# A change to a kernel

A Trainium2 kernel in raw Bass. Each change is traced through the code before it is run; then its result is given, and at the end why.

## The inputs

From the reference program:

~~~python
kernel_name = 'mk_xattn_ffn_d2_seqx_r4_a01c77'
~~~

The reference program's inputs, by name, type and shape:

~~~text
x: float32 [1, 2048, 256]
ctx_1024: float32 [1, 1601, 256]
mask_Bx1xSxS2_bk1: bool [1, 1, 2048, 1601]
L0_xattn_Wq: float32 [256, 256]
L0_xattn_bq: float32 [256]
L0_xattn_Wk: float32 [256, 256]
L0_xattn_bk: float32 [256]
L0_xattn_Wv: float32 [256, 256]
L0_xattn_bv: float32 [256]
L0_xattn_Wo: float32 [256, 256]
L0_xattn_bo: float32 [256]
L0_ffn_Wr: float32 [256, 8]
L0_ffn_br: float32 [8]
L0_ffn_W1: float32 [8, 256, 256]
L0_ffn_b1: float32 [8, 256]
L0_ffn_W2: float32 [8, 256, 256]
L0_ffn_b2: float32 [8, 256]
L1_xattn_Wq: float32 [256, 256]
L1_xattn_bq: float32 [256]
L1_xattn_Wk: float32 [256, 256]
L1_xattn_bk: float32 [256]
L1_xattn_Wv: float32 [256, 256]
L1_xattn_bv: float32 [256]
L1_xattn_Wo: float32 [256, 256]
L1_xattn_bo: float32 [256]
L1_ffn_Wm: float32 [256, 256]
L1_ffn_bm: float32 [256]
L1_ffn_expert_emb: float32 [32, 16]
L1_ffn_W1: float32 [16, 32, 128]
L1_ffn_b1: float32 [16, 128]
L1_ffn_W2: float32 [16, 128, 32]
L1_ffn_b2: float32 [16, 32]
L1_ffn_Wo: float32 [256, 256]
L1_ffn_bo: float32 [256]
~~~

## The kernel

This version passes the check below. Parts that the changes do not touch are left out, as marked.

~~~python
import concourse.bass as bass
from concourse import mybir
from contextlib import ExitStack
FP32 = mybir.dt.float32
BF16 = mybir.dt.bfloat16
U8 = mybir.dt.uint8
I32 = mybir.dt.int32
U32 = mybir.dt.uint32
ALU = mybir.AluOpType
ACT = mybir.ActivationFunctionType
AXIS = mybir.AxisListType
P = 128
T = 2048
D = 256
DC = D // P
S = 1601
H = 16
DH = D // H
TB = 512
NB = T // TB
# ... lines 21 to 25 left out
HU = 4
QUADS = H // HU
UNITS = QUADS * NB
QSLOTS = 3
FIRST = (0, 4 * DH)
# ... lines 31 to 43 left out
class Chain:
    def __init__(self, eng, sem):
        self.eng, self.sem, self.base, self.n = eng, sem, 0, 0
    def at(self, base):
# ... lines 48 to 68 left out
def place_shared(nc, ctx):
    m = Shared()
    def sb(name, shape, dt):
        return ctx.enter_context(nc.sbuf_tensor(name, shape, dt))
# ... lines 73 to 81 left out
    m.gates = sb("gates", [P, NT], FP32)
# ... lines 83 to 120 left out
def normalize(nc, m, dve, link, xb, xn, stats, mv, rstd, stats_ready, rstd_ready, at):
# ... lines 122 to 129 left out
    dve.wait_ge(rstd_ready, at + 1)
# ... lines 131 to 134 left out
def root(nc, pool, m, mv, ve, rstd, stats_ready, ve_ready, rstd_ready, at):
    hold(pool, stats_ready, at + 1, m.passed)
    nc.gpsimd.tensor_scalar(ve[:], mv[:, :, 1], EPS, None, ALU.add).then_inc(ve_ready, 1)
    pool.wait_ge(ve_ready, at + 1)
    nc.gpsimd.tensor_tensor(rstd[:], ve[:], m.minus_half[:, 0:mv.shape[1]], ALU.pow).then_inc(rstd_ready, 1)
OUT = 16 * 3 * DC
def store_parts(eng, d, kind, layer, parts, cols, n, out):
    for k in range(DC):
        rows = slice(k * 3 * P, (k + 1) * 3 * P)
        first, other = (d[kind + part][layer][rows, cols].rearrange("(p g) c -> p g c", g=3) for part in ("_first", "_other"))
        two = parts[:, 0:1, k, 0:n].to_broadcast([P, 2, n]) if kind == "q" else parts[:, 1:3, k, 0:n]
        eng.dma_start(first[:, 0:2, :], two).then_inc(out, 16)
        one = 1 if kind == "q" else 2
        eng.dma_start(first[:, 2:3, :], parts[:, one:one + 1, k, 0:n]).then_inc(out, 16)
# ... lines 149 to 151 left out
def prepare(nc, m, d, mask, fast):
    with ExitStack() as ctx:
        def sb(name, shape, dt):
            return ctx.enter_context(nc.sbuf_tensor("a_" + name, shape, dt))
# ... lines 156 to 196 left out
        def turns(eng, body):
            assert NB == SFULL + 1 and KT == SFULL * TT + 1
# ... lines 199 to 202 left out
        def _(sp):
# ... lines 204 to 206 left out
            def load(i, last):
# ... lines 208 to 216 left out
            def store(i, cols):
                for s, kind, l in ((K0, "k", 0), (K1, "k", 1), (Q, "q", 0)):
                    n = TB if s == Q else cols
                    hold(sp, split_done[s], i + 1, m.passed)
                    store_parts(sp, d, kind, l, parts[s], bass.ds(i * TB, n), n, parts_out[s])
# ... lines 222 to 225 left out
            load(0, False)
# ... lines 227 to 241 left out
            for buf in m.q:
                for par in range(2):
                    at = FIRST[par] + 3 * DH
                    sp.dma_start(buf[at:at + 1, 2 * par:2 * par + 2, :],
                                 m.one_rows[0:1, 0:TB].unsqueeze(1).to_broadcast([1, 2, TB])).then_inc(m.fast_ones, 16)
            with sp.Fori(0, SFULL - 1) as i:
                load(i + 1, False)
                store(i, TB)
            load(SFULL, True)
            store(SFULL - 1, TB)
            store(SFULL, KLAST)
            for s in range(3):
                sp.wait_ge(parts_out[s], OUT * (NB + 1))
# ... lines 255 to 260 left out
        def _(pool):
# ... lines 262 to 265 left out
            def body(i, tiles, rows):
                pool.dma_start(mraw[:, bass.ds(i * TT, TT), :],
                               m_rows[bass.ds(i * TB, TB), :].rearrange("(j p) s -> p j s", p=P)).then_inc(m_in, 16)
                root(nc, pool, m, mv, ve, rstd, stats_ready, ve_ready, rstd_ready, i)
# ... lines 270 to 272 left out
        def _(act):
# ... lines 274 to 283 left out
            def copy_v(i, l, tiles, rows):
                act.wait_ge(v_done, i * 2 + (l + 1))
                v = pC[:].rearrange("p k (j d) -> p (k j) d", d=D)
                half = -(-tiles // 2)
                for j in range(0, tiles, half):
                    ins = nc.scalar.copy(m.v[l][0:rows, bass.ds(i * TT + j, half), :], v[0:rows, j:j + half, :])
                ins.then_inc(v_copied, 1)
            def cast(i, first):
                act.wait_ge(m_in, 16 * (i + 1))
                for j in (first, first + 1):
# ... lines 294 to 316 left out
        def _(dve):
# ... lines 318 to 332 left out
            def body(i, tiles, rows):
                cols = tiles * P if tiles > 1 else rows
                link.at(i * LINKS)
# ... lines 336 to 344 left out
            dve.wait_ge(split_done[Q], NB)
# ... lines 346 to 349 left out
            link.at(NB * LINKS)
# ... lines 351 to 364 left out
        def _(pe):
# ... lines 366 to 385 left out
            def project(s, src, cols):
                for k in range(DC):
                    for c in range(DC):
                        last = nc.tensor.matmul(pP[s][:, k, 0:cols], weight[s][:, c, k * P:k * P + P],
                                                src[:, c, 0:cols], start=c == 0, stop=c == DC - 1)
                last.then_inc(proj[s], 1)
# ... lines 392 to 398 left out
            def body(i, tiles, rows):
# ... lines 400 to 409 left out
                project(K0, cT, cols)
                values(0, tiles, rows)
                pe.wait_ge(xT_ready, i + 1)
                project(K1, cT, cols)
                project(Q, xT, TB)
# ... lines 415 to 417 left out
            for s in (K0, K1):
                pe.wait_ge(kf_ready[s], NB)
# ... lines 420 to 426 left out
            pe.wait_ge(kf_ready[Q], NB)
            pe.wait_ge(bv_ready, 1)
            for l, wo in enumerate((m.wo0, m.wo1)):
                for c in range(DC):
                    last = nc.tensor.matmul(pX[:, 0, l * D:(l + 1) * D], bv_wide[:, l, c, :], wo[:, c, :],
                                            start=c == 0, stop=c == DC - 1)
            last.then_inc(bv_made, 1)
class PairNorm:
# ... lines 435 to 462 left out
    def gpsimd(t, pool, p):
        root(t.nc, pool, t.m, t.mv, t.ve, t.rstd, t.stats_ready, t.ve_ready, t.rstd_ready, p)
# ... lines 465 to 469 left out
OPENING = (("fetch", 5800), ("invert", 700), ("keep", 3200), ("load", 6500))
class Opening:
# ... lines 472 to 476 left out
    def gpsimd(t, pool, j, name):
        rows = slice(j * H, (j + 1) * H)
        if name == "fetch":
            sums = t.d["sums"].rearrange("(n u r) (a c) -> u r n a c", u=2, r=DH, a=P // H)[1, 0, rows]
            pool.dma_start(t.sums[j][:], sums).then_inc(t.sums_in, 16)
        elif name == "keep":
            pool.wait_ge(t.inverted, j + 1)
            pool.dma_start(t.d["inverses"].rearrange("n (a c) -> n a c", a=P // H)[rows], t.sums[j][:]).then_inc(t.inv_out, 16)
        elif name == "load":
            pool.wait_ge(t.inv_out, 16 * (j + 1))
            load_quotient(pool, t.d, j, t.m.work[2 * j], t.m.work[2 * j + 1], t.x_in)
    def vector(t, dve, j, name):
        if name == "invert":
# ... lines 490 to 493 left out
def load_quotient(eng, d, j, num, inv, sem):
    src = d["sums"].rearrange("(j h u r) c -> j u h r c", h=H, j=NB, u=2)[j, 0]
# ... lines 496 to 505 left out
def router(nc, m, d, causal):
    with ExitStack() as ctx:
        def sb(name, shape, dt=FP32):
            return ctx.enter_context(nc.sbuf_tensor("r_" + name, shape, dt))
# ... lines 510 to 512 left out
        blocks = range(NB)
# ... lines 514 to 538 left out
        logits, lT_ready, l_ready, lowered, expd = sem("logits"), sem("lT_ready"), sem("l_ready"), sem("lowered"), sem("expd")
        picked, summed, counted, slotted = sem("picked"), sem("summed"), sem("counted"), sem("slotted")
        consts, own, zeroed, scattered = sem("consts"), sem("own"), sem("zeroed"), sem("scattered")
        top, den, gate, best, pos, off, drop, keep, fs = range(9)
# ... lines 543 to 545 left out
        def _(sp):
# ... lines 547 to 549 left out
            rest = slice(OPENED * H, NB * H)
# ... lines 551 to 571 left out
        def _(pool):
# ... lines 573 to 576 left out
            def scale(i):
                root(nc, pool, m, mv[i], ve[i], rstd[i], stats_ready, ve_ready, rstd_ready, i)
# ... lines 579 to 595 left out
        def _(act):
# ... lines 597 to 600 left out
            for i in blocks:
# ... lines 602 to 604 left out
                if i == NB - 1:
                    exponential(0)
                act.wait_ge(logits, i + 1)
# ... lines 608 to 610 left out
        def _(dve):
            link = Chain(dve, own)
            V = nc.vector
            def divide(i):
# ... lines 615 to 631 left out
            def norm(i):
# ... lines 633 to 637 left out
            def choose(p):
# ... lines 639 to 662 left out
                link(V.reciprocal(c[:, gate, :], c[:, den, :]))
            def send(p):
# ... lines 665 to 670 left out
                V.tensor_scalar(c[:, keep, :], c[:, pos, :], float(CAP), None, ALU.is_lt)
                link(V.tensor_tensor(c[:, fs, :], c[:, pos, :], c[:, off, :], ALU.add))
                link(V.tensor_tensor(m.slots[:, p * PT:(p + 1) * PT], c[:, fs, :], c[:, drop, :], ALU.add))
                V.tensor_tensor(m.gates[:, p * PT:(p + 1) * PT], c[:, gate, :], c[:, keep, :], ALU.mult)
                for j in range(PT):
                    V.tensor_scalar(rows[:, p * PT + j, :], rows[:, p * PT + j, :], c[:, gate, j:j + 1], None, ALU.mult
                                    ).then_inc(slotted, 1)
            divide(0)
            divide(1)
# ... lines 680 to 687 left out
            norm(0)
            add(1)
            divide(2)
            norm(1)
            divide(3)
            add(2)
            norm(2)
            add(3)
            norm(3)
            choose(0)
            send(0)
            choose(1)
            send(1)
        @block.tensor
        def _(pe):
            def project(i):
                pe.wait_ge(divided, i + 1)
                wait(pe, added, i - 1)
                to = pa[i % 2][:].rearrange("p k (j d) -> p (k j) d", d=D)
                for j in range(TT):
                    for c in range(DC):
                        last = nc.tensor.matmul(to[:, j, :], num[i][:, c, j * P:(j + 1) * P], m.wo0[:, c, :],
                                                start=c == 0, stop=c == DC - 1)
                last.then_inc(projected, 1)
# ... lines 712 to 718 left out
            def route(i):
# ... lines 720 to 723 left out
                last.then_inc(logits, 1)
            def turn_logits(i):
                pe.wait_ge(lT_ready, i + 1)
                if i == NB - 1:
# ... lines 728 to 743 left out
            project(0)
            project(1)
            turn(0)
            project(2)
# ... lines 748 to 750 left out
            project(3)
# ... lines 752 to 759 left out
            pe.wait_ge(added, NB)
            count(0)
            count(1)
def experts(nc, m, d):
    with ExitStack() as ctx:
        def sb(name, shape, dt):
            return ctx.enter_context(nc.sbuf_tensor("f_" + name, shape, dt))
# ... lines 767 to 876 left out
def gather(nc, m, d, causal):
    with ExitStack() as ctx:
        def sb(name, shape, dt=FP32):
            return ctx.enter_context(nc.sbuf_tensor("g_" + name, shape, dt))
        def sem(name):
            return m.semaphore(nc, "g_" + name)
        norm = PairNorm(nc, ctx, m, "g_")
# ... lines 884 to 892 left out
        eo_in = [sem(f"eo_in{p}") for p in range(NB // 2)]
# ... lines 894 to 898 left out
        def _(sp):
# ... lines 900 to 905 left out
            with sp.Fori(0, NB // 2) as p:
# ... lines 907 to 909 left out
            for b in range(2):
                sp.wait_ge(parts_out[b], OUT * (NB // 2 + 1))
# ... lines 912 to 914 left out
        def _(pool):
            for p in range(NB // 2):
# ... lines 917 to 922 left out
            for p in range(NB // 2):
                norm.gpsimd(pool, p)
        @block.scalar
        def _(act):
            act.wait_ge(w_in, 16)
            with act.Fori(0, NB // 2) as p:
# ... lines 929 to 937 left out
        def _(dve):
            link = Chain(dve, own)
            V = nc.vector
            LINKS = 2 + PairNorm.LINKS + 3 * 2
            for p in range(NB // 2):
                V.memset(eo[:, p * 2 * TT:(p + 1) * 2 * TT, :], 0.0).then_inc(cleared, 1)
            for p in range(NB // 2):
                link.at(p * LINKS)
                dve.wait_ge(eo_in[p], 16 * 2 * TT)
                ready = []
                for b in range(2):
                    for j in range(TT):
                        n = (p * 2 + b) * TT + j
                        x = m.x[:, n, :]
                        ins = V.scalar_tensor_tensor(out=x, in0=eo[:, n, :], scalar=m.gates[:, n:n + 1], in1=x,
                                                     op0=ALU.mult, op1=ALU.add)
                    ready.append(link.mark(ins))
                norm.vector(dve, link, p, ready, xn)
                marks = []
                for b in range(2):
                    dve.wait_ge(kf_ready, p * 2 + b + 1)
                    dve.wait_ge(parts_out[b], OUT * (p + 1))
                    marks.append(link.mark(V.tensor_copy(parts[b][:, 0], kf[b][:])))
                    link.wait(marks[-1])
                    marks.append(link.mark(V.tensor_tensor(rest[:], kf[b][:], parts[b][:, 0], ALU.subtract)))
                    link.wait(marks[-1])
                    marks.append(link.mark(V.tensor_copy(parts[b][:, 1], rest[:])))
                    link.wait(marks[-1])
                    V.tensor_tensor(parts[b][:, 2], rest[:], parts[b][:, 1], ALU.subtract).then_inc(split_done, 1)
            assert link.n == LINKS, link.n
        @block.tensor
        def _(pe):
            with pe.Fori(0, NB // 2) as p:
                for b in range(2):
                    pe.wait_ge(norm.xn_ready, p * 2 + b + 1)
                    turn_block(nc, m, pa[b], xn, b).then_inc(turned, 1)
                for b in range(2):
                    pe.wait_ge(xT_ready, p * 2 + b + 1)
                    for k in range(DC):
                        for c in range(DC):
                            last = nc.tensor.matmul(pq[b][:, k, :], m.wq1[:, c, k * P:(k + 1) * P], xT[b][:, c, :],
                                                    start=c == 0, stop=c == DC - 1)
                    last.then_inc(proj, 1)
CLOSED_IN_ATTENTION = 3
GATES = 19
ON_DVE = (0, 1, 4, 9, 13)
LOWEST = 3e38
POOL_STEPS = ("fetch", "keep", "load", "divide", "root", "norm", "send") + tuple(
    f"gate{n}" for n in range(GATES) if n not in ON_DVE)
ACT_EMPTIES = ("turn0", "turn1", "hidden0", "hidden1", "gates")
COMPARES = (2, 6, 7, 11, 15)
CHAIN = (("fetch", 5800), ("invert", 700), ("keep", 3200), ("load", 6500), ("divide", 2900), ("out0", 970), ("out1", 970),
         ("stats0", 760), ("stats1", 760), ("mean", 420), ("root", 1900), ("norm", 5600), ("turn0", 1000), ("turn1", 1000),
         ("hidden0", 1850), ("hidden1", 1850), ("logits", 1950), ("exp", 620)
         ) + tuple((f"gate{n}", 760 if n in ON_DVE else 1600 if n in COMPARES else 1350) for n in range(GATES)
                   ) + (("gates", 1000), ("send", 800))
EMPTYING = {"logits": 1450}
def group_steps(groups):
    steps = [[] for _ in range(groups)]
    def put(j, **at):
        for name, g in at.items():
            steps[g].append((j, name))
# ... lines 1000 to 1008 stand in the diff
    PARTS = {"out0": 2, "out1": 2, "turn0": 2, "turn1": 2, "hidden0": 2, "hidden1": 2, "logits": 4, "gates": 2}
    G = TT * HM
    HC = HM // DC
    CONSTS = 1 + E2
    WEIGHTS = 2 + HC
    TOP, DEN, BEST = range(3)
    OWN = 3 + GATES - 1
    def __init__(t, nc, ctx, m, d, hw):
        def sb(name, shape, dt=FP32):
            return ctx.enter_context(nc.sbuf_tensor("w_" + name, shape, dt))
        def sem(name):
            return nc.alloc_semaphore("w_" + name)
        t.nc, t.m, t.d, t.hw = nc, m, d, hw
        t.sums = sb("sums", [P, H * TB // P])
        t.num, t.inv = m.work[0], m.work[1]
        t.xT = t.inv
        t.xn = as_rows(m.work[2])
        t.wm, t.bm = sb("wm", [P, DC, D]), sb("bm", [P, DC])
        t.emb, t.rank = sb("emb", [P, t.HC * E2]), sb("rank", [P, t.G, E2])
        t.stats, t.mv = sb("stats", [P, TT, 6]), sb("mv", [P, TT, 2])
        t.ve, t.rstd = sb("ve", [P, TT]), sb("rstd", [P, TT])
        t.l, t.w = (m.work[3][:, n, :].rearrange("p (g e) -> p g e", e=E2) for n in range(2))
        t.key, t.first, t.off = (sb(n, [P, t.G, E2]) for n in ("key", "first", "off"))
        t.col = sb("col", [P, 3, t.G])
        t.wT = sb("wT", [P, TB])
        t.consts, t.w_in, t.own = sem("consts"), sem("w_in"), sem("own")
        t.sums_in, t.inverted, t.inv_out, t.x_in = sem("sums_in"), sem("inverted"), sem("inv_out"), sem("x_in")
        t.divided, t.biased = sem("divided"), sem("biased")
        t.made, t.taken = sem("made"), sem("taken")
        t.stats_ready, t.ve_ready, t.rstd_ready, t.xn_ready = (
            sem("stats_ready"), sem("ve_ready"), sem("rstd_ready"), sem("xn_ready"))
        t.expd, t.weighed, t.stored = sem("expd"), sem("weighed"), sem("stored")
    def weights(t, sp, u):
        nc, d = t.nc, t.d
        if u == 0:
            sp.dma_start(t.wm[:], d["L1_ffn_Wm"].rearrange("(k p) n -> p k n", p=P)).then_inc(t.w_in, 16)
        elif u == 1:
            with nc.allow_non_contiguous_dma(reason="a bias as a column"):
                sp.dma_start(t.bm[:], d["L1_ffn_bm"].rearrange("(k p) -> p k", p=P)).then_inc(t.w_in, 16)
        elif u == 2:
            sp.wait_ge(t.consts, t.CONSTS)
            for a in range(t.HC):
                sp.dma_start(t.emb[a * HD:(a + 1) * HD, a * E2:(a + 1) * E2], d["L1_ffn_expert_emb"]
                             ).then_inc(t.w_in, 16)
    def constants(t, pool):
        t.nc.gpsimd.memset(t.emb[:], 0.0).then_inc(t.consts, 1)
        for e in range(E2):
            t.nc.gpsimd.memset(t.rank[:, :, e], float(E2 - e)).then_inc(t.consts, 1)
    def x_tile(t, j, n):
        return t.m.x[:, j * TT + n, :]
    def gpsimd(t, pool, j, name):
        nc, d = t.nc, t.d
        rows = slice(j * H, (j + 1) * H)
        if name == "fetch":
            sums = d["sums"].rearrange("(n u r) (a c) -> u r n a c", u=2, r=DH, a=P // H)[1, 0, rows]
            pool.dma_start(t.sums[:], sums).then_inc(t.sums_in, 16)
            if j == 0:
                hold(pool, t.w_in, 16 * t.WEIGHTS, t.m.passed)
            x = t.m.x[:, j * TT:(j + 1) * TT, :]
            nc.gpsimd.tensor_tensor(x, x, t.m.bo[:, 1, :].unsqueeze(1).to_broadcast([P, TT, D]), ALU.add).then_inc(t.biased, 1)
        elif name == "keep":
            pool.wait_ge(t.inverted, j + 1)
            pool.dma_start(d["inverses"].rearrange("n (a c) -> n a c", a=P // H)[rows], t.sums[:]).then_inc(t.inv_out, 16)
        elif name == "load":
# ... lines 1073 to 1075 left out
            src = d["sums"].rearrange("(j h u r) c -> j u h r c", h=H, j=NB, u=2)[j, 0]
# ... lines 1077 to 1081 left out
        elif name == "divide":
            hold(pool, t.x_in, 16 * 2 * DC * (j + 1), t.m.passed)
            nc.gpsimd.tensor_tensor(t.num[:], t.num[:], t.inv[:], ALU.mult).then_inc(t.divided, 1)
        elif name.startswith("gate") and name in POOL_STEPS:
            t.pick(pool, j, int(name[4:]))
        elif name == "root":
            root(nc, pool, t.m, t.mv, t.ve, t.rstd, t.stats_ready, t.ve_ready, t.rstd_ready, j)
        elif name == "norm":
# ... lines 1090 to 1094 left out
        elif name == "send":
            pool.wait_ge(t.taken, 8 * j + 8)
            pool.dma_start(d["w_t"][j * P:(j + 1) * P, :], t.wT[:]).then_inc(t.stored, 16)
    def scalar(t, act, j, name, of=None):
        copy = t.nc.scalar.copy
        if name == "exp":
# ... lines 1101 to 1105 left out
        if n < 4:
            copy(t.xT[:, n - 2, :], of).then_inc(t.taken, 1)
        elif n < 6:
            t.nc.scalar.activation(t.hw.h[:, j, n - 4, :], of, ACT.Identity, bias=t.bm[:, n - 4:n - 3]
                                   ).then_inc(t.taken, 1)
        else:
            if j:
                act.wait_ge(t.stored, 16 * j)
            copy(t.wT[:], of).then_inc(t.taken, 1)
    def tensor(t, pe, j, name, to, parts=None):
        nc, n = t.nc, Closing.HALVES[name]
        parts = range(Closing.PARTS[name]) if parts is None else parts
# ... lines 1118 to 1130 left out
        for k in parts:
            if n < 2:
                at = (2 * n + k) * P
                for c in range(DC):
                    last = nc.tensor.matmul(to[:, k * D:(k + 1) * D], t.num[:, c, at:at + P], t.m.wo1[:, c, :],
# ... lines 1136 to 1142 left out
            elif n == 6:
                for c in range(DC):
                    at = (k * HM + c * t.HC) * E2
                    last = nc.tensor.matmul(to[:, at:at + t.HC * E2], t.hw.h[:, j, c, k * P:(k + 1) * P], t.emb[:],
# ... lines 1147 to 1151 left out
        if Closing.PARTS[name] - 1 in parts:
# ... lines 1153 to 1155 left out
    def take(t, dve, j, name, of):
        V, n = t.nc.vector, Closing.HALVES[name]
        dve.wait_ge(t.made, 8 * j + n + 1)
        if n < 2:
# ... lines 1160 to 1162 left out
            ins = V.tensor_tensor(x, x, of, ALU.add)
        elif n < 4:
            ins = V.tensor_copy(t.xT[:, n - 2, :], of)
        elif n < 6:
            ins = V.tensor_scalar(t.hw.h[:, j, n - 4, :], of, t.bm[:, n - 4:n - 3], None, ALU.add)
        elif n == 6:
            logits = of.rearrange("p (g e) -> p g e", e=E2)
            V.tensor_reduce(t.col[:, t.TOP, :], logits, AXIS.X, ALU.max).then_inc(t.own, 1)
            dve.wait_ge(t.own, t.OWN * j + 3)
            ins = V.tensor_tensor(t.l[:], logits, t.wide(t.TOP), ALU.subtract)
        else:
            if j:
                dve.wait_ge(t.stored, 16 * j)
            ins = V.tensor_copy(t.wT[:], of)
        ins.then_inc(t.taken, 1)
    def vector(t, dve, j, name):
        V = t.nc.vector
        if name == "invert":
            dve.wait_ge(t.sums_in, 16 * (j + 1))
            V.reciprocal(t.sums[:], t.sums[:]).then_inc(t.inverted, 1)
        elif name in ("stats0", "stats1"):
            half = int(name[-1])
            dve.wait_ge(t.taken, 8 * j + half + 1)
            for n in (2 * half, 2 * half + 1):
                ins = V.bn_stats(t.stats[:, n, :], t.x_tile(j, n))
            ins.then_inc(t.own, 1)
        elif name == "mean":
# ... lines 1190 to 1193 left out
        elif name.startswith("gate") and name not in POOL_STEPS and name != "gates":
# ... lines 1195 to 1209 left out
    def pick(t, pool, j, n):
# ... lines 1211 to 1218 left out
        elif n == 6:
            ins = eng.tensor_scalar(t.first[:], t.off[:], 0.0, None, ALU.is_equal)
# ... lines 1221 to 1228 left out
        elif n == 16:
            ins = eng.tensor_tensor(t.first[:], t.first[:], t.off[:], ALU.add)
        elif n == 17:
            ins = eng.tensor_tensor(t.first[:], t.first[:], t.w[:], ALU.mult)
        else:
            ins = eng.tensor_tensor(t.w[:], t.first[:], t.wide(t.DEN), ALU.mult)
        ins.then_inc(t.weighed if n == GATES - 1 else t.own, 1)
class Path:
    def __init__(self, name, kts, pbufs, kslots, causal=False, row=False, masked=False, tails=(), steps=()):
# ... lines 1238 to 1241 left out
        self.units = [(a, j) for j in range(NB) for a in range(QUADS)]
# ... lines 1243 to 1265 left out
        at = 0
        for e in range(-1, self.first_chunk[-1]):
            if e >= 0:
                self.ring_of_chunk.append(at)
                at += 1
            for u, n in self.early if e < 0 else self.slots[e]:
                if n == len(self.pieces[u]):
                    self.ring_of_neg[u] = at
                    at += 1
# ... lines 1275 to 1283 left out
    def plan(self):
# ... lines 1285 to 1293 left out
        while c < len(chunks) or w < len(tiles) or p < len(pieces):
            choice = []
            while x < len(chain):
                j, name, ns = chain[x]
                if name == "fetch" and clear is None:
# ... lines 1299 to 1305 left out
                elif name == "exp":
# ... lines 1307 to 1315 left out
                if name == "send" or x == len(chain) or chain[x][0] != j:
# ... lines 1317 to 1319 left out
            if p < len(pieces):
                u, n = pieces[p]
                at = pe
                older = [v for v in range(u) if self.turn[v] <= self.turn[u] - self.kslots]
                for v in ([u - QSLOTS] if u >= QSLOTS else []) + older[-1:]:
                    at = max(at, end[v] + 6000) if v in end else None
                    if at is None:
                        break
                if at is not None and n == len(self.pieces[u]):
                    choice.append((max(at, dve + 1000, ring[-RING] + 200 if len(ring) >= RING else 0), 0))
                elif at is not None:
                    choice.append((max(at, taken[-2] + 140 if len(taken) > 1 else 0), 0))
# ... lines 1332 to 1341 left out
            if what < 0:
# ... lines 1343 to 1348 left out
                else:
                    dve = clear = max(dve, pe + 100) + EMPTYING.get(name, 730)
                taken.append(clear)
            elif what == 0:
# ... lines 1353 to 1360 left out
                else:
                    t, _, _, first, last = self.pieces[u][n]
                    pe += (last - first) * 0.417 + (230 if self.diagonal(u, t, last) else 0)
                    dve = max(dve, pe + 100) + 2 * (last - first) * 1.03 + 75
# ... lines 1365 to 1391 left out
def load_heads(eng, to, stacks, path, a, cols, pad, sem):
    first, other = stacks
    for par in range(2):
# ... lines 1395 to 1397 left out
        eng.dma_start(to[FIRST[par]:FIRST[par] + 3 * DH, 2 * par:2 * par + 2, 0:cols.stop - cols.start],
                      first.rearrange("(n r) c -> r n c", r=3 * DH)[:, h:h + HU - 1:2, cols]).then_inc(sem, 16)
# ... lines 1400 to 1415 left out
def attend(nc, m, d, layer, paths, mask=None, tail=None, hw=None):
    with ExitStack() as ctx:
        def sb(name, shape, dt):
            return ctx.enter_context(nc.sbuf_tensor(f"t{layer}_" + name, shape, dt))
# ... lines 1420 to 1436 left out
        class Sems:
            def __init__(s, name):
# ... lines 1439 to 1447 left out
                s.piece = sem("piece")
# ... lines 1449 to 1476 left out
        def _(sp):
            def run(path, s):
# ... lines 1479 to 1485 left out
                def store(u):
                    a, j = path.units[u]
                    sp.wait_ge(s.copied, u + 1)
                    row = (j * QUADS + a) * P
                    sp.dma_start(d["sums"][row:row + P, :], osb[u % 2][:]).then_inc(s.stored[u % 2], 16)
                if path.row:
                    for b in range(path.kslots):
                        for par in range(2):
                            at = FIRST[par] + 3 * DH
                            sp.dma_start(k[b][at:at + 1, 2 * par:2 * par + 2, :],
                                         m.mask_row[at:at + 1, :].unsqueeze(1).to_broadcast([1, 2, S - CF])
# ... lines 1497 to 1504 left out
                for u in range(UNITS):
# ... lines 1506 to 1513 left out
                    if u:
                        store(u - 1)
                    if u + 1 < UNITS:
                        neg(u + 1)
                    if hw:
                        tail.weights(sp, u)
                    if hw and u >= QUADS:
                        hw.load(nc, d, sp, u - QUADS)
                store(UNITS - 1)
# ... lines 1523 to 1526 left out
        def _(pool):
            def run(path, s):
# ... lines 1529 to 1531 left out
                def values(l):
# ... lines 1533 to 1535 left out
                    at = slice(a * HU * DH, (a + 1) * HU * DH)
                    lo, hi = path.kts[0], KT - 1
                    nc.gpsimd.tensor_copy(vo[l % 2][:, lo:hi, :, 0:DH],
                                          m.v[layer][:, lo:hi, at].rearrange("p k (h r) -> p k h r", r=DH)
                                          ).then_inc(s.v_in, 1)
                    nc.gpsimd.tensor_copy(vo[l % 2][0:KLAST, hi, :, 0:DH],
                                          m.v[layer][0:KLAST, hi, at].rearrange("p (h r) -> p h r", r=DH)
                                          ).then_inc(s.v_in, 1)
                values(0)
                for u in range(UNITS):
                    new = (u == 0 or path.turn[u] != path.turn[u - 1]) and path.turn[u] + 1 < path.turns
                    if hw and u == 1:
                        tail.constants(pool)
                    for i, kt in enumerate(path.keys[u]):
                        if new and i == 3:
                            values(path.turn[u] + 1)
                        for e in range(path.first_chunk[u] + HU * i, path.first_chunk[u] + HU * (i + 1)):
                            for j, name in path.slots[e]:
                                if name == "fetch":
# ... lines 1555 to 1564 left out
                if not hw:
# ... lines 1566 to 1568 left out
        def _(act):
            def run(path, s):
# ... lines 1571 to 1592 left out
                for u in range(UNITS):
                    for i in range(len(path.keys[u])):
                        for h in range(HU):
                            e = path.first_chunk[u] + HU * i + h
                            exponential(u, i, h)
                            for of, n in path.slots[e]:
                                if n == "exp":
                                    tail.scalar(act, of, n)
                                elif n in ACT_EMPTIES:
                                    tail.scalar(act, of, n, mx[path.use_of[of, n] % 2][:, 0, :])
                                elif isinstance(n, str):
                                    pass
                                elif n == len(path.pieces[of]):
                                    copy_shift(of)
                            for of, n in path.due[e]:
                                if n == len(path.keys[of]) - 1:
                                    copy_sums(of)
            choose(act, run)
        @block.vector
        def _(dve):
            def run(path, s):
                link = Chain(dve, s.own)
                def piece(u, n):
                    g = path.use_of[u, n]
                    t, part, pair, c, end = path.pieces[u][n]
                    dve.wait_ge(s.piece, path.first_piece[u] + n + 1)
                    nc.vector.tensor_reduce(part_max[:, :, pair, t, part], mx[g % 2][:, :, 0:end - c],
                                            AXIS.X, ALU.max).then_inc(s.taken, 1)
                def negate(u):
# ... lines 1622 to 1624 left out
                    link.at(u * 3)
# ... lines 1626 to 1633 left out
                def take(u, n):
                    if n < len(path.pieces[u]):
                        piece(u, n)
# ... lines 1637 to 1646 left out
                for u in range(UNITS):
                    if path.masked and u % QUADS == 0:
                        turn_mask(u)
                    for e in range(path.first_chunk[u], path.first_chunk[u + 1]):
                        for of, n in path.slots[e]:
                            if n in Closing.HALVES and n not in ACT_EMPTIES:
                                tail.take(dve, of, n, mx[path.use_of[of, n] % 2][:, 0, :])
                            elif isinstance(n, str):
                                tail.vector(dve, of, n)
                            else:
                                take(of, n)
            choose(dve, run)
        @block.tensor
        def _(pe):
            def run(path, s):
# ... lines 1662 to 1676 left out
                def score(u, i, h):
                    kt, c = path.keys[u][i], path.start(u, i)
                    rows, r = keys_of(kt), path.ring_of_chunk[path.first_chunk[u] + HU * i + h]
                    at = kt * P - path.c0
# ... lines 1681 to 1685 left out
                    last = nc.tensor.matmul(ps, k[path.turn[u] % path.kslots][whole, h, at:at + rows],
# ... lines 1687 to 1711 left out
                def bank_free(g):
                    if g >= 2:
                        of, n = path.uses[g - 2]
                        if n in Closing.HALVES:
                            pe.wait_ge(tail.taken, 8 * of + Closing.HALVES[n] + 1)
                        else:
                            pe.wait_ge(s.taken, path.first_piece[of] + n + 1)
                def piece(u, n):
# ... lines 1720 to 1743 left out
                        if diag:
                            last = nc.tensor.matmul(mx[g % 2][:, par, tile * P - c:end - c], m.neg_big[:],
                                                    m.late_key_q[:, 0:end - tile * P], start=False, stop=True)
                    last.then_inc(s.piece, 1)
                for u, n in path.early:
                    piece(u, n)
                for u in range(UNITS):
                    if path.masked and u % QUADS == 0:
                        turn_mask(u)
                    for i in range(len(path.keys[u])):
                        for h in range(HU):
                            score(u, i, h)
                            e = path.first_chunk[u] + HU * i + h
                            for of, n in path.due[e]:
                                weigh(of, n)
                            for of, n in path.slots[e]:
                                if n in Closing.HALVES:
                                    g = path.use_of[of, n]
                                    bank_free(g)
                                    tail.tensor(pe, of, n, mx[g % 2][:, 0, :])
                                elif not isinstance(n, str):
                                    piece(of, n)
            choose(pe, run)
class HeadWeights:
    LOADS = 4 + 1 + 4 + 1 + 1 + 1
    def __init__(t, nc, ctx, m):
        def sb(name, shape):
            return ctx.enter_context(nc.sbuf_tensor("x_" + name, shape, FP32))
        t.h = sb("h", [P, NB, DC, TB])
        t.w1 = sb("w1", [P, E2, F2])
        t.w2 = sb("w2", [F2, E2, HD])
        t.b1 = sb("b1", [F2, E2])
        t.b2 = sb("b2", [P, E2])
        t.wo = sb("wo", [P, DC, D])
        t.bo = sb("bo", [P, D])
        t.w_in = nc.alloc_semaphore("x_w_in")
    def load(t, nc, d, eng, n):
        if n < 4:
            eng.dma_start(t.w1[n * HD:(n + 1) * HD, :, :], d["L1_ffn_W1"].rearrange("e k f -> k e f")).then_inc(t.w_in, 16)
        elif n < 8:
            with nc.allow_non_contiguous_dma(reason="biases as columns"):
                eng.dma_start(t.b2[(n - 4) * HD:(n - 3) * HD, :], d["L1_ffn_b2"].rearrange("e f -> f e")).then_inc(t.w_in, 16)
        elif n == 8:
            with nc.allow_non_contiguous_dma(reason="biases as columns"):
                eng.dma_start(t.b1[:], d["L1_ffn_b1"].rearrange("e f -> f e")).then_inc(t.w_in, 16)
        elif n == 9:
            eng.dma_start(t.w2[:], d["L1_ffn_W2"].rearrange("e f o -> f e o")).then_inc(t.w_in, 16)
        elif n == 10:
            eng.dma_start(t.wo[:], d["L1_ffn_Wo"].rearrange("(k p) n -> p k n", p=P)).then_inc(t.w_in, 16)
        elif n == 11:
            eng.dma_start(t.bo[:], d["L1_ffn_bo"].rearrange("(a n) -> a n", a=1).to_broadcast([P, D])).then_inc(t.w_in, 16)
def head_experts(nc, m, d, hw, tail):
    with ExitStack() as ctx:
        def sb(name, shape):
            return ctx.enter_context(nc.sbuf_tensor("x_" + name, shape, FP32))
        def sem(name):
            return m.semaphore(nc, "x_" + name)
        HC = HM // DC
        RING = 3
        HB = 4
# ... lines 1804 to 1809 stand in the diff
        weighed_ = [sb(f"we{n}", [P, TB]) for n in range(2)]
        acc = [[sb(f"acc{b}{c}", [P, TB]) for c in range(DC)] for b in range(2)]
        pu = [ctx.enter_context(nc.psum_tensor(f"x_pu{n}", [F2, 2 * TB], FP32)) for n in range(RING)]
        pe_ = ctx.enter_context(nc.psum_tensor("x_pe", [P, TB], FP32))
        po = ctx.enter_context(nc.psum_tensor("x_po", [P, 2 * D], FP32))
        up, active, down, taken, summed = sem("up"), sem("active"), sem("down"), sem("taken"), sem("summed")
        projected, added, biased, out_done = sem("projected"), sem("added"), sem("biased"), sem("out_done")
# ... lines 1817 to 1822 stand in the diff
        def sums_by(i, c):
            return (i * DC + c + 1) * (E2 - 1)
        def tiles(i, piece):
            return slice(i * TT + piece * 2, i * TT + piece * 2 + 2)
        @block.sync
        def _(sp):
            def gates(i, c):
                for k in range(CHUNKS):
                    if i:
                        sp.wait_ge(taken, ((i - 1) * DC + c) * E2 + (k + 1) * CHUNK)
                    for a in range(HC):
                        row = i * P + (c * HC + a) * E2 + k * CHUNK
                        src = d["w_t"][row:row + CHUNK, :].rearrange("(o e) c -> o (e c)", o=1)
                        sp.dma_start(wb[c][a * HD:(a + 1) * HD, k * CHUNK:(k + 1) * CHUNK, :].rearrange("p e c -> p (e c)"),
                                     src.to_broadcast([HD, CHUNK * TB])).then_inc(gates_in[c][k], 16)
            def store(i):
                for piece in range(PIECES):
                    sp.wait_ge(added, i * PIECES + piece + 1)
                    row = (i * TT + piece * 2) * P
                    sp.dma_start(d["out_rows"][row:row + 2 * P, :].rearrange("(j p) d -> p j d", p=P),
                                 m.x[:, tiles(i, piece), :]).then_inc(out_done, 16)
# ... lines 1844 to 1853 stand in the diff
            def bias(i):
                x = m.x[:, i * TT:(i + 1) * TT, :]
                nc.gpsimd.tensor_tensor(x, x, hw.bo[:].unsqueeze(1).to_broadcast([P, TT, D]), ALU.add).then_inc(biased, 1)
            pool.wait_ge(hw.w_in, 16 * hw.LOADS)
            for g in range(GROUPS_):
                for j, name in steps[g]:
                    tail.gpsimd(pool, j, name)
                if g in bias_at:
                    pool.wait_ge(tail.xn_ready, bias_at.index(g) + 1)
                    bias(bias_at.index(g))
        @block.scalar
        def _(act):
            act.wait_ge(hw.w_in, 16 * hw.LOADS)
            for g in range(GROUPS_):
                _, _, e = place(g)
                for half in range(2):
                    n = 2 * g + half
                    act.wait_ge(up, g + 1)
                    if g >= 2:
                        act.wait_ge(down, g - 1)
                    nc.scalar.activation(hm[n % HB][:], pu[n % RING][:], ACT.Gelu, bias=hw.b1[:, e:e + 1]
                                         ).then_inc(active, 1)
                for j, name in steps[g]:
                    if name == "exp":
                        tail.scalar(act, j, name)
        @block.vector
        def _(dve):
            V = nc.vector
            dve.wait_ge(hw.w_in, 16 * hw.LOADS)
            def result(i, piece):
                dve.wait_ge(biased, i + 1)
                dve.wait_ge(projected, i * PIECES + piece + 1)
                x = m.x[:, tiles(i, piece), :].rearrange("p j d -> p (j d)")
                V.tensor_tensor(x, x, po[:], ALU.add).then_inc(added, 1)
            for g in range(GROUPS_):
                i, c, e = place(g)
                to = acc[i % 2][c]
                dve.wait_ge(down, g + 1)
                if e % CHUNK == 0:
                    dve.wait_ge(gates_in[c][e // CHUNK], (i + 1) * (16 * HC))
                if e == 0 and i >= 2:
                    dve.wait_ge(projected, (i - 1) * PIECES)
                V.scalar_tensor_tensor(out=weighed_[e % 2][:] if e else to[:], in0=pe_[:], scalar=hw.b2[:, e:e + 1],
                                       in1=wb[c][:, e, :], op0=ALU.add, op1=ALU.mult).then_inc(taken, 1)
                if e:
                    dve.wait_ge(taken, g + 1)
# ... lines 1900 to 1907 stand in the diff
                    else:
                        tail.vector(dve, j, name)
            for piece in range(PIECES):
                result(NB - 1, piece)
        @block.tensor
        def _(pe):
            pe.wait_ge(hw.w_in, 16 * hw.LOADS)
            def raise_(g):
                i, c, e = place(g)
                if g:
                    pe.wait_ge(active, 2 * g - 1)
                for a in range(HC):
                    to = pu[(2 * g + a // 2) % RING][:, a % 2 * TB:(a % 2 + 1) * TB]
                    last = nc.tensor.matmul(to, hw.w1[a * HD:(a + 1) * HD, e, :], hw.h[a * HD:(a + 1) * HD, i, c, :],
                                            start=True, stop=True)
                last.then_inc(up, 1)
            def lower(g):
                _, _, e = place(g)
                pe.wait_ge(active, 2 * g + 2)
                if g:
                    pe.wait_ge(taken, g)
                for a in range(HC):
                    last = nc.tensor.matmul(pe_[a * HD:(a + 1) * HD, :], hw.w2[:, e, :],
# ... lines 1931 to 1946 stand in the diff
                i, c, e = place(g)
# ... lines 1948 to 1958 stand in the diff
                        if part >= 0:
                            if part == 0:
                                wait(pe, added, done)
                                pe.wait_ge(tail.taken, 8 * j + Closing.HALVES[name])
# ... lines 1963 to 1971 stand in the diff
            ("slots_in", (T, D), FP32), ("slots_out", (T, D), FP32))
def program(nc, d, out):
    d = dict(d)
    for name, shape, dt in _SCRATCH:
        d[name] = nc.dram_tensor(name, shape, dt, kind="Internal").ap()
    for n in _STACKS:
        d[n] = [d[n + "0"], d[n + "1"]]
    d["x_rows"] = d["x"].rearrange("a t d -> (a t) d")
    d["out_rows"] = out.rearrange("a t d -> (a t) d")
    fast = Path("f", list(range(FAST_FROM, KT)), 4, 3, row=True, tails=range(OPENED), steps=OPENING)
    full = Path("a", list(range(KT)), 2, 2, masked=True, tails=range(OPENED), steps=OPENING)
    causal = Path("c", list(range(KT)), 4, 3, causal=True, tails=range(CLOSED_IN_ATTENTION), steps=CHAIN)
    with ExitStack() as ctx:
        m = place_shared(nc, ctx)
        with ExitStack() as first:
            place_first(nc, first, m)
            mask = first.enter_context(nc.sbuf_tensor("mask", [P, NT * S], BF16))
            prepare(nc, m, d, mask, fast)
            attend(nc, m, d, 0, [fast, full], mask, Opening(nc, first, m, d))
        m.x = ctx.enter_context(nc.sbuf_tensor("x", [P, NT, D], FP32))
        hw = HeadWeights(nc, ctx, m)
        tail = Closing(nc, ctx, m, d, hw)
        inner = ctx.enter_context(ExitStack())
        m.k = [inner.enter_context(nc.sbuf_tensor(f"k{b}", [P, HU, S], BF16)) for b in range(3)]
        m.clear_semaphores(nc)
        router(nc, m, d, causal)
        experts(nc, m, d)
        gather(nc, m, d, causal)
        m.clear_semaphores(nc)
        attend(nc, m, d, 1, [causal], tail=tail, hw=hw)
        inner.close()
        head_experts(nc, m, d, hw, tail)
_INS = ['x', 'ctx_1024', 'mask_Bx1xSxS2_bk1'] + [
    f'L{l}_xattn_{n}' for l in range(2) for n in ('Wq', 'bq', 'Wk', 'bk', 'Wv', 'bv', 'Wo', 'bo')] + [
    f'L0_ffn_{n}' for n in ('Wr', 'br', 'W1', 'b1', 'W2', 'b2')] + [
    f'L1_ffn_{n}' for n in ('Wm', 'bm', 'expert_emb', 'W1', 'b1', 'W2', 'b2', 'Wo', 'bo')]
def kernel(**inputs):
    import numpy as np
    import concourse.bacc as bacc
    from concourse.bass_utils import run_bass_kernel_spmd
    nc = bacc.Bacc("TRN2", target_bir_lowering=False, num_devices=1)
    arrays, d = {}, {}
    for name in _INS:
        a = np.ascontiguousarray(inputs[name])
        arrays["in_" + name] = a
        d[name] = nc.dram_tensor("in_" + name, a.shape, mybir.dt.from_np(a.dtype), kind="ExternalInput").ap()
    d["mask"] = d["mask_Bx1xSxS2_bk1"]
    out = nc.dram_tensor("out_0", (1, T, D), FP32, kind="ExternalOutput").ap()
    program(nc, d, out)
    return run_bass_kernel_spmd(nc, [arrays], core_ids=[0]).results[0]["out_0"]
~~~

## The check

Each version is built for the chip and then run in the instruction-level simulator with its race detector on. The run must end, and the outputs must be finite and agree with the reference within bounds. A version can fail by a data race, a semaphore race, a deadlock, NaN or inf, wrong values, a read of memory that it has not written, or a refusal by the build. The simulator fills memory that was never written with NaN and refuses most reads of bytes that still belong to an earlier tile. The race detector takes semaphore waits and drains, with what follows from them, as order. Queue order serves between TensorE's matmuls and transposes, except in the row-tile case below; on another engine it does not order a compute instruction's write after an earlier compute instruction's read, whatever the distance. It also counts as data races, when nothing orders them, two engines on one PSUM bank and 32-partition quadrant, reads included; two matmuls from different row tiles of one tiling mode into one bank and quadrant; and two Pool instructions in which different Q7 cores both read or both write the same 16 partitions, the cores being counted from each operand's start partition. A wait on an engine's compute instruction covers its earlier compute instructions. Most reads of SBUF or PSUM bytes last written under another tensor's name are refused, padding included.

## Change 1, to the kernel above

~~~diff
--- before.py
+++ after.py
@@ -1000,9 +1000,9 @@
     if CLOSED_IN_ATTENTION < 3:
         put(2, out0=2, out1=4, stats0=3, stats1=5, mean=5, root=5, norm=5, turn0=10, turn1=12, hidden0=14, hidden1=16,
             logits=20, exp=21, gates=44, send=45, **{f"gate{n}": 22 + n for n in range(GATES)})
-    put(3, fetch=8, invert=13, keep=13, load=18, divide=26, out0=48, out1=50, stats0=49, stats1=51, mean=51, root=51,
-        norm=51, turn0=56, turn1=58, hidden0=60, hidden1=62, logits=77, exp=78, gates=91, send=92,
-        **{f"gate{n}": 79 + n // 2 for n in range(GATES)})
+    put(3, fetch=8, invert=13, keep=13, load=18, divide=26, out0=50, out1=52, stats0=51, stats1=53, mean=53, root=53,
+        norm=53, turn0=58, turn1=60, hidden0=62, hidden1=64, logits=68, exp=69, gates=82, send=83,
+        **{f"gate{n}": 70 + n // 2 for n in range(GATES)})
     return steps
 class Closing:
     HALVES = {"out0": 0, "out1": 1, "turn0": 2, "turn1": 3, "hidden0": 4, "hidden1": 5, "logits": 6, "gates": 7}
@@ -1804,6 +1804,7 @@
         CHUNK = 4
         CHUNKS = E2 // CHUNK
         PIECES = TT // 2
+        PARTS = 16
         GROUPS_ = NB * DC * E2
         wb = [sb(f"wb{c}", [P, E2, TB]) for c in range(DC)]
         hm = [sb(f"hm{n}", [F2, 2 * TB]) for n in range(HB)]
@@ -1817,6 +1818,9 @@
         gates_in = [[sem(f"gates_in{c}{k}") for k in range(CHUNKS)] for c in range(DC)]
         block = ctx.enter_context(nc.Block())
         steps = group_steps(GROUPS_)
+        HALF = PARTS // PIECES
+        project_at = {first + n: (i, half * HALF + n) for i, half, first in (
+            (0, 0, 33), (0, 1, 41), (1, 0, 69), (1, 1, 83), (2, 0, 97), (2, 1, 105)) for n in range(HALF)}
         bias_at = [i * DC * E2 + DC * E2 - 1 for i in range(NB)]
         def place(g):
             return g // (DC * E2), g // E2 % DC, g % E2
@@ -1844,10 +1848,11 @@
             for i in range(NB):
                 sp.wait_ge(tail.stored, 16 * (i + 1))
                 gates(i, 0)
-                if i:
-                    store(i - 1)
+                if i > 1:
+                    store(i - 2)
                 gates(i, 1)
-            store(NB - 1)
+            for i in (NB - 2, NB - 1):
+                store(i)
             sp.wait_ge(out_done, 16 * NB * PIECES)
         @block.gpsimd
         def _(pool):
@@ -1900,8 +1905,9 @@
                     if e > 1:
                         dve.wait_ge(summed, sums_by(i, c) - E2 + e)
                     V.tensor_tensor(to[:], to[:], weighed_[e % 2][:], ALU.add).then_inc(summed, 1)
-                if i and c == 0 and e in (3, 6):
-                    result(i - 1, 0 if e == 3 else 1)
+                of, n = project_at.get(g, (0, 0))
+                if n % HALF == HALF - 1:
+                    result(of, n // HALF)
                 for j, name in steps[g + 1] if g + 1 < GROUPS_ else ():
                     if name in Closing.HALVES:
                         tail.take(dve, j, name, po[:])
@@ -1931,16 +1937,16 @@
                                             hm[(2 * g + a // 2) % HB][:, a % 2 * TB:(a % 2 + 1) * TB],
                                             start=True, stop=True)
                 last.then_inc(down, 1)
-            def project(i, piece, j):
-                if j == 0:
+            def project(i, n):
+                piece, j, h, c = n // HALF, n // 4 % 2, n // 2 % 2, n % 2
+                if n % HALF == 0:
                     pe.wait_ge(summed, sums_by(i, DC - 1))
                     if i or piece:
                         pe.wait_ge(added, i * PIECES + piece)
                 at = (piece * 2 + j) * P
-                for c in range(DC):
-                    last = nc.tensor.matmul(po[:, j * D:(j + 1) * D], acc[i % 2][c][:, at:at + P], hw.wo[:, c, :],
-                                            start=c == 0, stop=c == DC - 1)
-                if j == 1:
+                last = nc.tensor.matmul(po[:, j * D + h * P:j * D + (h + 1) * P], acc[i % 2][c][:, at:at + P],
+                                        hw.wo[:, c, h * P:(h + 1) * P], start=c == 0, stop=c == DC - 1)
+                if n % HALF == HALF - 1:
                     last.then_inc(projected, 1)
             done, emptied = 0, 8 * CLOSED_IN_ATTENTION
             for g in range(GROUPS_):
@@ -1948,11 +1954,12 @@
                 raise_(g)
                 if g:
                     lower(g - 1)
-                if i and c == 0 and e in (3, 4, 6, 7):
-                    if e in (3, 6):
+                if g in project_at:
+                    of, n = project_at[g]
+                    if n % HALF == 0:
                         pe.wait_ge(tail.taken, emptied)
-                    project(i - 1, e // 6, (e - 3) % 3)
-                    done = (i - 1) * PIECES + e // 6 + 1
+                    project(of, n)
+                    done = of * PIECES + n // HALF + 1
                 for ahead in range(4):
                     for j, name in steps[g + ahead] if g + ahead < GROUPS_ else ():
                         part = Closing.PARTS.get(name, 0) - 1 - ahead
@@ -1963,9 +1970,8 @@
                             tail.tensor(pe, j, name, po[:], (part,))
                             emptied = 8 * j + Closing.HALVES[name] + 1
             lower(GROUPS_ - 1)
-            for piece in range(PIECES):
-                for j in range(2):
-                    project(NB - 1, piece, j)
+            for n in range(PARTS):
+                project(NB - 1, n)
 _STACKS = [kind + part for kind in "qk" for part in ("_first", "_other")]
 _SCRATCH = tuple((f"{n}{l}", (3 * D + 3 * DH, T if n[0] == "q" else S), BF16) for n in _STACKS for l in range(2)) + (("sums", (H * P, TB), FP32),
             ("inverses", (H * NB, TB), FP32), ("w_t", (NB * HM * E2, TB), FP32),
~~~

### Trace

1. The hunks in the order of the diff.
 - `group_steps`: block 3 closing steps move. out0/out1 48/50 to 50/52, stats to hidden1 by +2, logits 77 to 68, exp 78 to 69, gate n from 79+n//2 to 70+n//2, gates 91 to 82, send 92 to 83. Touches bank `po`, `tail.taken`, `tail.made`, `tail.stored`.
 - `PARTS = 16`, `HALF`, `project_at`: a table from group to (block, part).
 - SP: `store` runs two blocks late, with two stores after the loop. Touches `added`, `out_done`, `m.x`.
 - DVE: `result` is placed by the table. Touches `po`, `biased`, `projected`, `added`.
 - PE `project(i, n)`: one matmul of 128 columns per call. Touches `po`, `acc`, `hw.wo`, `summed`, `added`, `projected`.
 - PE loop: calls by table, with a new formula for `done`.
 - PE end: sixteen calls for block 3.

2. Constants. `w_t` has NB·HM·E2 rows, block j takes P=128 rows (`j * P:(j + 1) * P`), so HM·E2=128. Logits put TT·HM·E2=4·128=512 columns into `po` [P,512], one 2 KiB bank. The old steps reach 92 and `GROUPS_ = NB * DC * E2`. The emb layout places HC blocks of HD rows on 128 partitions. Four `w1` loads at `n * HD` give HD=32 and HC=4, so HM=8 and E2=16. `GROUPS_`=128 and `place(g)`=(g//32, g//16%2, g%16).

3. The table. HALF=16//2=8. Block 0 takes groups 33-40 (n 0-7) and 41-48 (n 8-15); block 1 takes 69-76 and 83-90; block 2 takes 97-104 and 105-112. No group appears twice. Block 3 is done after the loop. The default `(0, 0)` on DVE has n%8=0, so it triggers no result.

4. `project` by hand. n=0: piece 0, j 0, h 0, c 0. n=1: c 1. n=2: h 1. n=4: j 1. n=7: j=h=c=1. The output `po[:, j*D + h*P : j*D + (h+1)*P]` covers 0-127, 128-255, 256-383, 384-511. Operands are `acc` [128,128] and `hw.wo[:, c, h*P:(h+1)*P]` [128,128], legal fp32 SBUF operands. Each region gets c=0 then c=1, and all four are full at n=7, when `last.then_inc(projected, 1)` fires. Values match the old 256-wide product.

5. Does splitting an accumulation over groups lose its written bits? The Trainium skill's PSUM page says a first matmul clears the bits of the whole bank on the written quadrants, not the data. Between c=0 at group g and c=1 at g+1, PE issues `raise_` into `pu`, `lower` into `pe_`, and possibly tail parts into `po`. `pu` and `pe_` are other PSUM tensors: `pu` is two banks each by three, `pe_` one, `po` one, eight in all. Each quarter of `po` is finished before the next quarter's start, so clearing its bits is harmless. Row tiles of `raise_` write only `pu`. What remains is the tail parts.

6. Tail parts in `po`. A part is issued at step−ahead with `part = PARTS - 1 - ahead`. out0=50: groups 49, 50. out1=52: 51, 52. turn0: 57, 58. turn1: 59, 60. hidden0: 61, 62. hidden1: 63, 64. logits=68 with 4 parts: 65, 66, 67, 68. gates=82: 81, 82. Against 33-48, 69-76, 83-90, 97-112: no overlap. Logits end at 68 and project starts at 69, a seam of one group.

7. Seams of `po`, first entry and exit. Group 33: `pe.wait_ge(tail.taken, emptied)` with 24, met by three closed blocks, and `summed` ≥ 2·15=30, met by DVE 31, which needs `down` 32 from PE 32. Group 41: `added` ≥ 1 comes from DVE 40, which needs `down` 41; `lower(40)` stands ahead of `project` in group 41, so no cycle. Group 49: `done` = 0·2+1+1 = 2, `wait(pe, added, done)`; DVE 48 adds it after `down` 49 from `lower(48)`, earlier in group 49. Closed.

8. Middle seams. Group 69 waits `tail.taken` ≥ 31; DVE takes logits in iteration 67 (`steps[g + 1]`), after `made` from PE 68. DVE 67 needs `down` 68 from PE 68, issued before the tail part. Also `summed` ≥ 60 (DVE 63) and `added` ≥ 2. Group 81: `done`=1·2+0+1=3, reached in DVE 76, which needs `projected` 3 from PE 76. Group 83: `taken` ≥ 32 from DVE 81, after `made` from PE 82, and `added` ≥ 3. Group 97: `summed` ≥ 90 from DVE 95, `added` ≥ 4 from DVE 90. Group 105: `added` ≥ 5 from DVE 104 after `lower(104)` in PE 105. All ordered.

9. Last trips. `project(3, 0)` waits `summed` ≥ 120 and `added` ≥ 6 (DVE 112). n=8 waits `added` ≥ 7, given by `result(3, 0)` in the final DVE loop after `projected` 7. `result(3, 1)` needs 8, given by n=15. Semaphores total 8 as before.

10. Is `acc` overwritten while still being projected? DVE at e=0, i=2 waits `projected` ≥ 2: PE 48, ahead of DVE 64. At i=3 it waits `projected` ≥ 4: PE 90, ahead of DVE 96. Blocks 1 and 3 share `acc[1]`; block 2's projection in 97-112 reads `acc[0]` while block 3 writes `acc[1]`. The line `dve.wait_ge(projected, (i - 1) * PIECES)` closes the race, and its producers come ahead of it, so it does not deadlock. Later parts n=1..7 have no wait of their own, but they follow the `summed` wait of n=0 in PE program order.

11. `biased`. Pool biases after groups 31, 63, 95, 127. DVE 40 needs 1, DVE 76 needs 2, DVE 104 needs 3. Before group 63 Pool passes root and norm at 53, fed by DVE 52 (mean). Before 95 it passes the picks and the send at 83, fed by DVE 81. None needs DVE 104 or later. Order holds.

12. The shifted chain. stats0 runs in DVE 50 after take out0 in 49; stats1 in 52 after take out1 in 51; mean follows in the same list. exp on ScalarE 69 follows the logits take of 67; that engine's activations for group 69 come first, so DVE 69, which runs gate 0, does not block them. Differences from logits to exp, gates and send stay 1, 14, 15. Gate 4 (DVE 71), 9 (73) and 13 (75) wait only for earlier Pool picks; the picks lie between the biases at 63 and 95. The wait lines of `pick` are left out; keyword order is unchanged, so the sequence of `own` increments is unchanged. `hw.h` of block 3 is written by DVE 61 and 63 and first raised at 96, after PE has waited `taken` ≥ 30.

13. SP. i=2: `gates(2, 0)`, `store(0)` needs `added` 2 (DVE 48), then `gates(2, 1)`, used at 80. i=3: `stored` ≥ 64 follows the send of step 83, then `gates(3, 0)` used at 96, `store(1)` needs `added` 4 (DVE 90), then `gates(3, 1)` used at 112. No store holds back a load needed to produce its own `added`. Afterwards stores 2 and 3. Eight stores meet `16 * NB * PIECES`. Each reads tiles that nothing writes after `added`.

14. Weighing. Every move of `po` between projection, result and tail passes a `projected`, `added`, `tail.made` or `tail.taken` wait whose producer precedes it, and no buffer or space is added. The riskiest new access is the part at group 69 overwriting logits in `po`; `pe.wait_ge(tail.taken, emptied)` with 31 closes it. The split accumulation holds by the bit rule. The forecast is a pass; residual doubt lies in the left-out wait lines.

Verdict before the run: it passes the check (chance of passing: 94 in 100).

### Result

The version passed the check.

## Why change 1 passed

A near version deadlocked:

~~~text
DeadlockException: Deadlock detected!
simulate(): machine quiescent with 6 timeline(s) still parked — deadlock:
  Core 0: DVE waits for SP, SP waits for DVE.
  The program has branches, so an instruction said to be still to come may never run.
  Core 0: DVE is stuck at I-22644 (TensorScalarPtr, kernel.py:1900): x_gates_in10 (Sem156) is 64 and must be >= 128. SP I-21432 (DMACopy, kernel.py:1840) would add 16, but comes 1 instruction after I-21430, where SP is stuck; 11 more instructions would add to it.
[cut]
~~~

From that version to this one:

~~~diff
--- before.py
+++ after.py
@@ -1849,8 +1849,9 @@
                 sp.wait_ge(tail.stored, 16 * (i + 1))
                 gates(i, 0)
-                if i:
-                    store(i - 1)
+                if i > 1:
+                    store(i - 2)
                 gates(i, 1)
-            store(NB - 1)
+            for i in (NB - 2, NB - 1):
+                store(i)
             sp.wait_ge(out_done, 16 * NB * PIECES)
         @block.gpsimd
~~~

The easiest break is SP's in-order stream: a store that waits for `added` stands in front of `gates(i, 1)`. The change moves block 0's second result to DVE group 48. That is also the group where DVE first needs block 1's second set of gates.

In the near version, SP at i=1 runs `gates(1, 0)`, then `store(0)`, whose second piece waits for `added` ≥ 2. DVE group 48 waits on `gates_in[1][0]` for (1+1)·64 = 128 before it reaches `result(0, 1)`. The message fits: `x_gates_in10` is 64, which is block 0's four loads. The missing copy is queued behind I-21430. That copy plus the 11 others make 12, the four loads of each of blocks 1 to 3. I-21430 is likely the second-piece store or its wait; the message does not name its semaphore.

Here `if i > 1:` with `store(i - 2)` leaves nothing between the two loads at i=1. At i=2, `store(0)` needs DVE 48, and `gates(2, 1)` is first used at 80. At i=3, `store(1)` needs DVE 90, and `gates(3, 1)` is first used at 112. Stores 2 and 3 follow every load.

The rule comes from the code and the message: SP cannot issue a load past an unmet wait.

On a chip. No chip run of this version is shown, and a pass in the simulator leaves that open.

The trace in hindsight. The forecast was right. Step 13 decided it: it pairs `store(0)` with DVE 48 and group 80, and `store(1)` with DVE 90, and concludes that no store holds back a load its own `added` needs. It never spells out i=1, where `gates(1, 1)` is first used at group 48, the trip that hung the near version. Step 14 ranks group 69 as riskiest instead. Step 12 rests on the left-out lines of `pick`, and step 11 on those of `norm`; the pass settles both for the simulator only.

To carry over. When results move later in one engine's order, find for each store queued before loads the group that feeds its wait and the group that first needs those loads, including the first trip that has a store; the feeding result must not stand behind the wait for those loads.
